# A change to a kernel

A Trainium2 kernel in Tile for eight cores. Each change is traced through the code before it is run; then its result is given, and at the end why.

## The inputs

From the reference program:

~~~python
kernel_name = 'mk_prb_d1_jaxref_r4_e9536c'
_drawn_inputs = setup_float32
def setup_float32(seed: int=0):
    np.random.seed(seed)
    _w = jnp.asarray
    def _L0_attn_setup():
        import jax, jax.numpy as jnp
        import numpy as np
        D_MODEL = 256
        N_HEADS = 16
        D_HEAD = D_MODEL // N_HEADS
        B, T = (2, 512)
        EPS = 1e-05
        key = jax.random.key(0)
        ks = jax.random.split(key, 5)
        s = 1.0 / np.sqrt(D_MODEL)
        return {'x': jax.random.normal(ks[0], (B, T, D_MODEL), dtype=jnp.float32), 'W_q': jax.random.normal(ks[1], (D_MODEL, D_MODEL), dtype=jnp.float32) * s, 'W_k': jax.random.normal(ks[2], (D_MODEL, D_MODEL), dtype=jnp.float32) * s, 'W_v': jax.random.normal(ks[3], (D_MODEL, D_MODEL), dtype=jnp.float32) * s, 'W_o': jax.random.normal(ks[4], (D_MODEL, D_MODEL), dtype=jnp.float32) * s, 'gn_weight': jnp.ones((D_MODEL,), dtype=jnp.float32), 'gn_bias': jnp.zeros((D_MODEL,), dtype=jnp.float32)}
    _L0_attn_in = _L0_attn_setup()
    def _L0_ffn_setup():
        import jax, jax.numpy as jnp
        import numpy as np
        D, H, O, E, TOPK = (256, 1024, 256, 8, 2)
        B, L = (2, 512)
        ROUTE_SCALE = 1.0
        key = jax.random.key(0)
        ks = jax.random.split(key, 7)
        gb = float(np.sqrt(6.0 / (E + D)))
        return {'x': jax.random.normal(ks[0], (B, L, D), dtype=jnp.float32), 'gate_w': jax.random.uniform(ks[1], (E, D), jnp.float32, -gb, gb), 'gate_b': jnp.zeros((E,), jnp.float32), 'w1': jax.random.normal(ks[2], (E, D, H), jnp.float32) * 0.02, 'b1': jnp.zeros((E, H), jnp.float32), 'w2': jax.random.normal(ks[3], (E, H, O), jnp.float32) * 0.02, 'b2': jnp.zeros((E, O), jnp.float32)}
    _L0_ffn_in = _L0_ffn_setup()
    _d = {'L0_attn_x': _L0_attn_in['x'], 'L0_attn_W_q': _L0_attn_in['W_q'], 'L0_attn_W_k': _L0_attn_in['W_k'], 'L0_attn_W_v': _L0_attn_in['W_v'], 'L0_attn_W_o': _L0_attn_in['W_o'], 'L0_attn_gn_weight': _L0_attn_in['gn_weight'], 'L0_attn_gn_bias': _L0_attn_in['gn_bias'], 'L0_ffn_gate_w': _L0_ffn_in['gate_w'], 'L0_ffn_gate_b': _L0_ffn_in['gate_b'], 'L0_ffn_w1': _L0_ffn_in['w1'], 'L0_ffn_b1': _L0_ffn_in['b1'], 'L0_ffn_w2': _L0_ffn_in['w2'], 'L0_ffn_b2': _L0_ffn_in['b2']}
    _x0 = _d['L0_attn_x']
    _d['L0_attn_x'] = jax.random.normal(jax.random.fold_in(jax.random.key(0), 1), (4, 1024, 256), dtype=_x0.dtype)
    del _x0
    return _d
def setup_float32(seed=0):
    import zlib
    import numpy as np
    out = dict(_drawn_inputs(seed))
    spreads = {'L0_attn_gn_weight': (1.0, 0.2),
     'L0_attn_gn_bias': (0.0, 0.1),
     'L0_ffn_gate_b': (0.0, 0.721),
     'L0_ffn_b1': (0.0, 0.474),
     'L0_ffn_b2': (0.0, 0.1)}
    factors = {}
    for name, (base, spread) in spreads.items():
        noise = np.random.default_rng([zlib.crc32(name.encode()), seed]).standard_normal(out[name].shape)
        drawn = base * np.exp(spread * noise) if base else spread * noise
        out[name] = jnp.asarray(drawn.astype(out[name].dtype))
    for name, factor in factors.items():
        out[name] = (out[name] * factor).astype(out[name].dtype)
    return out
def setup_inputs():
    return {k: jnp.asarray(v).astype(jnp.bfloat16) for k, v in setup_float32(0).items()}
~~~

## The kernel

This version passes the check below.

~~~python
import math
from contextlib import ExitStack
import ml_dtypes
import numpy as np
from concourse import bass, mybir
from concourse.libnrt import PhysicalAddress, logical_to_physical_core_id, get_dma_mask_from_physical
BF = mybir.dt.bfloat16
F32 = mybir.dt.float32
OP = mybir.AluOpType
ACTF = mybir.ActivationFunctionType
ET = mybir.EngineType
EPS = 1e-5
NE, H = 8, 1024
def input_shard_spec():
    return {"L0_attn_x": (("core_a", "core_b"), "hbm", None)}
def _tables():
    h = np.arange(16)
    lng = np.log(1.0 - 2.0 ** (-5.0 - h.astype(np.float64)))
    p = np.arange(128)
    f = {}
    hp = np.stack([p // 16, 8 + p // 16], 1)
    f["lng"] = lng[hp]
    f["nlng"] = -lng[hp]
    tok = (np.arange(4)[None, :] * 128 + p[:, None]).astype(np.float64)
    f["dktok"] = np.exp(-tok[:, :, None] * lng[None, None, :]).reshape(128, 64)
    f["par"] = np.stack([(p // 16) % 2 == 0, (p // 16) % 2 == 1], 1).astype(np.float64)
    bd = (p[:, None] // 16 == p[None, :] // 16).astype(np.float64)
    f["bd"] = bd
    f["sid"] = (np.arange(8)[None, :] * 128 + p[:, None]).astype(np.float64)
    f["bd32"] = bd / 32.0
    f["bdg"] = np.concatenate([bd * np.exp(512 * lng[hp[:, g]])[:, None] for g in range(2)], 1)
    off, cols, n = {}, [], 0
    for k, v in f.items():
        off[k] = (n, n + v.shape[1])
        n += v.shape[1]
        cols.append(v)
    fp = np.concatenate(cols, 1).astype(np.float32)
    b = {}
    b["ident"] = np.eye(128)
    b["caus"] = (p[:, None] <= p[None, :]).astype(np.float64)
    b["tri"] = (p[:, None] < p[None, :]).astype(np.float64)
    b["tokp"] = 2 * np.stack([np.stack([np.full(128, 128.0 * t), p], 1) for t in range(4)], 1).reshape(128, 8)
    boff, bcols, n = {}, [], 0
    for k, v in b.items():
        boff[k] = (n, n + v.shape[1])
        n += v.shape[1]
        bcols.append(v)
    return fp, off, np.concatenate(bcols, 1).astype(ml_dtypes.bfloat16), boff
def kernel(tc, ins, outs):
    nc = tc.nc
    ctx = ExitStack()
    with ctx:
        _body(ctx, tc, nc, ins, outs[0])
def _peer(arm, r):
    k = logical_to_physical_core_id(arm.logical - arm.logical % 8 + r, arm.node_id_4)
    pa = PhysicalAddress.from_phys(k, node_id=arm.node_id_4)
    return pa, get_dma_mask_from_physical(arm.pa.phys, pa.phys)
def _body(ctx, tc, nc, ins, out):
    fp, fo, bp, bo = _tables()
    cp = ctx.enter_context(tc.sbuf_pool(name="const", bufs=1))
    wk = ctx.enter_context(tc.sbuf_pool(name="work", bufs=3))
    ps = ctx.enter_context(tc.psum_pool(name="ps", bufs=1))
    F16 = mybir.dt.float16
    def bank(name, tag, shape=(128, 512), dt=F32):
        return ps.tile(list(shape), dt, name=name, tag=tag, bufs=2 if tag == "b" else 1)
    sin = cp.tile([128, 2, 128], BF, name="sin")
    ssend = cp.tile([128, 2, 128], BF, name="ssend")
    zsend = cp.tile([128, 2, 128], BF, name="zsend")
    stin = cp.tile([128, 4], F32, name="stin")
    st = cp.tile([128, 4], F32, name="st")
    gat = cp.tile([128, 4, 8, 256], BF, name="gat")
    ot = cp.tile([128, 4, 256], BF, name="ot")
    cc = ctx.enter_context(tc.collective(
        replica_groups=[list(range(8))], sems=6, shared_outs=[sin[:], stin[:], gat[:]]))
    ctx.enter_context(tc.manual_schedule(engines={ET.PE, ET.Activation, ET.DVE, ET.Pool, ET.SP}))
    fdr = nc.inline_tensor(fp, name="ftab")
    bdr = nc.inline_tensor(bp, name="btab")
    xs = cp.tile([128, 4, 256], BF, name="xs")
    xd = ins["L0_attn_x"][0].rearrange("(t p) d -> p t d", p=128)
    for i in range(2):
        nc.sync.dma_start(out=xs[:, 2 * i:2 * i + 2], in_=xd[:, 2 * i:2 * i + 2])
    cb = cp.tile([128, bp.shape[1]], BF, name="cb")
    nc.scalar.dma_start(out=cb[:], in_=bdr[:, :])
    vg = cp.tile([16, 128], BF, name="vg")
    nc.scalar.dma_start(out=vg[:], in_=ins["L0_ffn_gate_w"][:, :].rearrange("e (c p) -> (e c) p", p=128))
    wn = cp.tile([128, 4, 2, 256], BF, name="wn")
    gb = cp.tile([128, 8], BF, name="gb")
    cf = cp.tile([128, fp.shape[1]], F32, name="cf")
    def loadw(en, i):
        k = "L0_attn_W_" + "qkvo"[i]
        en.dma_start(out=wn[:, i], in_=ins[k][:, :].rearrange("(m p) d -> p m d", p=128))
    loadw(nc.sync, 1)
    loadw(nc.sync, 2)
    nc.scalar.dma_start(out=gb[:], in_=ins["L0_ffn_gate_b"][:].unsqueeze(0).to_broadcast([128, 8]))
    nc.scalar.preload_act_table_set("natural_log_exp_and_others")
    loadw(nc.scalar, 3)
    loadw(nc.sync, 0)
    nc.sync.dma_start(out=cf[:], in_=fdr[:, :])
    B = lambda k: cb[:, bo[k][0]:bo[k][1]]
    F = lambda k: cf[:, fo[k][0]:fo[k][1]]
    ident = B("ident")
    vn = cp.tile([128, 128], BF, name="vn")
    nc.vector.memzero(vn[:])
    it = cp.tile([128, 512], F32, name="it")
    dq = cp.tile([128, 2, 512], F32, name="dq")
    dk = cp.tile([128, 2, 512], F32, name="dk")
    iota8 = cp.tile([128, 8], F32, name="iota8")
    io2 = cp.tile([128, 1024], F16, name="io2")
    for k, r0, nr in [("L0_ffn_b1", 0, 64), ("L0_ffn_b2", 64, 16)]:
        nc.gpsimd.dma_start(out=vn[r0:r0 + nr, :], in_=ins[k][:, :].rearrange("e (c p) -> (e c) p", p=128))
    for k, r0 in [("L0_attn_gn_weight", 96), ("L0_attn_gn_bias", 98)]:
        nc.gpsimd.dma_start(out=vn[r0:r0 + 2, :], in_=ins[k][:].rearrange("(c p) -> c p", p=128))
    nc.gpsimd.iota(it[:], pattern=[[1, 512]], base=0, channel_multiplier=0, allow_small_or_imprecise_dtypes=True)
    nc.gpsimd.iota(iota8[:], pattern=[[1, 8]], base=0, channel_multiplier=0, allow_small_or_imprecise_dtypes=True)
    nc.gpsimd.iota(io2[:], pattern=[[2, 1024]], base=0, channel_multiplier=0, allow_small_or_imprecise_dtypes=True)
    w1 = cp.tile([128, NE, 2, H], BF, name="w1")
    w2 = cp.tile([128, NE, 8, 256], BF, name="w2")
    def loade(es):
        for e in es:
            nc.sync.dma_start(out=w1[:, e], in_=ins["L0_ffn_w1"][e].rearrange("(k p) h -> p k h", p=128))
            nc.sync.dma_start(out=w2[:, e], in_=ins["L0_ffn_w2"][e].rearrange("(c p) o -> p c o", p=128))
    loade(range(4))
    ones = cp.tile([128, 128], BF, name="ones")
    nc.vector.memset(ones[:], 1.0)
    eps = cp.tile([128, 1], F32, name="eps")
    nc.vector.memset(eps[:], EPS)
    M = cp.tile([128, 6, 8], BF, name="M")
    nc.vector.memzero(M[:])
    ge = cp.tile([128, 8, 9], F32, name="ge")
    nc.vector.memzero(ge[:])
    vp = cp.tile([128, 4, 8, 3, 16], BF, name="vp")
    nc.gpsimd.memzero(vp[:])
    nc.gpsimd.memzero(zsend[:])
    xg = cp.tile([128, 2, 1536], BF, name="xg")
    nc.gpsimd.memzero(xg[:, :, 1024:1536])
    yg = cp.tile([128, 2, 1536], BF, name="yg")
    nc.gpsimd.memzero(yg[:, :, 0:512])
    yes = []
    for i in range(2):
        yes.append(cp.tile([128, 2, 512], BF, name="ye%d" % i))
        nc.gpsimd.memzero(yes[i][:])
    wz = cp.tile([128, 512], BF, name="wz")
    nc.vector.memzero(wz[:])
    def warm(n, tag="y"):
        pw = bank("warm", tag)
        for _ in range(n):
            nc.tensor.matmul(pw[:], lhsT=wz[:, 0:128], rhs=wz[:], start=True, stop=True, skip_group_check=True)
    warm(6)
    bs = cp.tile([128, 4, 6], F32, name="bs")
    mv = cp.tile([128, 4, 2], F32, name="mv")
    rstd = cp.tile([128, 4], F32, name="rstd")
    xn = cp.tile([128, 4, 256], BF, name="xn")
    xT = cp.tile([128, 2, 512], BF, name="xT")
    xnT = cp.tile([128, 2, 512], BF, name="xnT")
    wT = cp.tile([128, 4, 2, 256], BF, name="wT")
    A_, V_ = nc.scalar.copy, nc.vector.tensor_copy
    def turn(src, dst, i, cpy):
        pt = bank("ptx", "b", (128, 2, 256), BF)
        for k in range(2):
            for t in range(2):
                nc.tensor.transpose(pt[:, k, t * 128:(t + 1) * 128], src[:, 2 * i + t, k * 128:(k + 1) * 128], ident)
        cpy(out=dst[:, :, i * 256:(i + 1) * 256], in_=pt[:])
    def turnw(i, tag):
        pt = bank("pt", tag, (128, 2, 256), BF)
        for m in range(2):
            for k in range(2):
                nc.tensor.transpose(pt[:, k, m * 128:(m + 1) * 128], wn[:, i, m, k * 128:(k + 1) * 128], ident)
        A_(out=wT[:, i], in_=pt[:])
    for t in range(4):
        nc.vector.bn_stats(out=bs[:, t], in_=xs[:, t])
    for t in range(4):
        nc.vector.bn_aggr(out=mv[:, t], in_=bs[:, t])
    pvg = bank("pvg", "s0", (128, 16), BF)
    turn(xs, xT, 0, A_)
    nc.tensor.transpose(pvg[:], vg[:], ident[0:16, 0:16])
    gwT = cp.tile([128, 8, 2], BF, name="gwT")
    A_(out=gwT[:], in_=pvg[:].rearrange("p (e k) -> p e k", k=2))
    turn(xs, xT, 1, V_)
    nc.scalar.activation(out=rstd[:], in_=mv[:, :, 1], func=ACTF.Ln, bias=eps[:])
    nc.scalar.activation(out=rstd[:], in_=rstd[:], func=ACTF.Exp, scale=-0.5)
    gw = gwT[:].rearrange("p e k -> p k e")
    pl = bank("pl", "y", (128, 5, 8))
    for k in range(2):
        nc.tensor.matmul(pl[:, 4], lhsT=ones[:], rhs=gw[:, k], start=k == 0, stop=k == 1)
    for t in range(4):
        for k in range(2):
            nc.tensor.matmul(pl[:, t], lhsT=xT[:, k, t * 128:(t + 1) * 128], rhs=gw[:, k], start=k == 0, stop=k == 1)
    def norm(t):
        nc.vector.tensor_scalar(out=xn[:, t], in0=xs[:, t], scalar1=mv[:, t, 0:1], scalar2=rstd[:, t:t + 1],
                                op0=OP.subtract, op1=OP.mult)
    def decay(g):
        nc.scalar.activation(out=dq[:, g], in_=it[:], func=ACTF.Exp, scale=F("lng")[:, g:g + 1])
        nc.scalar.activation(out=dk[:, g], in_=it[:], func=ACTF.Exp, scale=F("nlng")[:, g:g + 1])
    norm(0)
    decay(0)
    turnw(0, "s0")
    turnw(1, "s1")
    lg = cp.tile([128, 4, 8], F32, name="lg")
    lm = cp.tile([128, 4, 8], F32, name="lm")
    G = cp.tile([128, 8], F32, name="G")
    bc = lambda ap: ap.unsqueeze(2).to_broadcast([128, 4, 8])
    V_(out=G[:], in_=pl[:, 4])
    nc.vector.tensor_mul(out=lm[:], in0=G[:].unsqueeze(1).to_broadcast([128, 4, 8]), in1=bc(mv[:, :, 0]))
    norm(1)
    nc.vector.tensor_sub(out=lg[:], in0=pl[:, 0:4], in1=lm[:])
    turn(xn, xnT, 0, A_)
    norm(2)
    nc.vector.tensor_mul(out=lg[:], in0=lg[:], in1=bc(rstd[:]))
    norm(3)
    turn(xn, xnT, 1, A_)
    turnw(2, "s2")
    nc.vector.tensor_add(out=lg[:], in0=lg[:], in1=gb[:].unsqueeze(1).to_broadcast([128, 4, 8]))
    m8 = cp.tile([128, 4, 8], F32, name="m8")
    i8 = cp.tile([128, 4, 8], mybir.dt.uint16, name="i8")
    for t in range(4):
        nc.vector.max(out=m8[:, t], in_=lg[:, t])
    for t in range(4):
        nc.vector.max_index(out=i8[:, t], in_max=m8[:, t], in_values=lg[:, t])
    i8f = cp.tile([128, 8], F32, name="i8f")
    nc.vector.tensor_tensor(out=i8f[:, 0:8:2], in0=i8[:, :, 0], in1=i8[:, :, 1], op=OP.min)
    nc.vector.tensor_tensor(out=i8f[:, 1:8:2], in0=i8[:, :, 0], in1=i8[:, :, 1], op=OP.max)
    oh = cp.tile([128, 8, 8], F32, name="oh")
    gt = cp.tile([128, 8, 8], F32, name="gt")
    io_b = iota8[:].unsqueeze(1).to_broadcast([128, 8, 8])
    i8_b = i8f[:].unsqueeze(2).to_broadcast([128, 8, 8])
    nc.vector.tensor_tensor(out=oh[:], in0=io_b, in1=i8_b, op=OP.is_equal)
    Mp = cp.tile([128, 4, 8], BF, name="Mp")
    nc.vector.tensor_add(out=M[:, 1:5], in0=oh[:, 0:8:2], in1=oh[:, 1:8:2])
    nc.vector.tensor_tensor(out=gt[:], in0=io_b, in1=i8_b, op=OP.is_gt)
    nc.vector.tensor_add(out=Mp[:], in0=gt[:, 0:8:2], in1=gt[:, 1:8:2])
    ex = cp.tile([128, 4, 8], F32, name="ex")
    sm = cp.tile([128, 4], F32, name="sm")
    rt = cp.tile([128, 4, 10], BF, name="rt")
    tid = cp.tile([128, 8], F32, name="tid")
    prs = cp.tile([128, 8, 10], F32, name="prs")
    gm = cp.tile([128, 8, 8], F32, name="gm")
    gs = cp.tile([128, 8], F32, name="gs")
    PT = cp.tile([128, 8, 512], BF, name="PT")
    def gates():
        nc.vector.tensor_sub(out=ex[:], in0=lg[:], in1=bc(m8[:, :, 0]))
        nc.scalar.activation(out=ex[:], in_=ex[:], func=ACTF.Exp)
        nc.vector.reduce_sum(out=sm[:], in_=ex[:], axis=mybir.AxisListType.X)
        nc.vector.reciprocal(out=sm[:], in_=sm[:])
        V_(out=rt[:, :, 0:2], in_=B("tokp").rearrange("p (t s) -> p t s", s=2))
        nc.vector.tensor_mul(out=rt[:, :, 2:10], in0=ex[:], in1=bc(sm[:]))
        nc.vector.tensor_tensor(out=ge[:, :, 0:8], in0=F("sid").unsqueeze(2).to_broadcast([128, 8, 8]),
                                in1=pps[:, 0].unsqueeze(1).to_broadcast([128, 8, 8]), op=OP.is_ge)
    def slots():
        pr = bank("pr", "b", (128, 8, 10))
        for b in range(8):
            for t in range(4):
                nc.tensor.matmul(pr[:, b], lhsT=P[:, t, b * 128:(b + 1) * 128], rhs=rt[:, t], start=t == 0, stop=t == 3,
                                 skip_group_check=True)
        V_(out=prs[:], in_=pr[:])
        nc.vector.tensor_add(out=tid[:], in0=prs[:, :, 0], in1=prs[:, :, 1])
        nc.vector.tensor_sub(out=gm[:], in0=ge[:, :, 0:8], in1=ge[:, :, 1:9])
        nc.vector.tensor_mul(out=gm[:], in0=gm[:], in1=prs[:, :, 2:10])
        nc.vector.reduce_sum(out=gs[:], in_=gm[:], axis=mybir.AxisListType.X)
    def ptab(b):
        nc.vector.tensor_scalar(out=PT[:, b], in0=io2[:, 0:512], scalar1=tid[:, b:b + 1], scalar2=gs[:, b:b + 1],
                                op0=OP.is_equal, op1=OP.mult)
    qd = cp.tile([128, 2, 512], BF, name="qd")
    qp = cp.tile([128, 2, 4, 2, 128], BF, name="qp")
    kd = cp.tile([128, 2, 512], BF, name="kd")
    kt = cp.tile([128, 4, 256], BF, name="kt")
    pqk = {}
    def proj(i, g, tag):
        pq = pqk[i, g] = bank("pqk", tag)
        for k in range(2):
            nc.tensor.matmul(pq[:], lhsT=wT[:, i, k, g * 128:(g + 1) * 128], rhs=xnT[:, k], start=k == 0, stop=k == 1)
    def qout(g):
        nc.vector.scalar_tensor_tensor(out=qd[:, g], in0=pqk[0, g][:], scalar=0.25, in1=dq[:, g], op0=OP.mult, op1=OP.mult)
    def qpar(g):
        for par in range(2):
            nc.vector.tensor_scalar(
                out=qp[:, g, :, par], in0=qd[:, g].rearrange("p (c i) -> p c i", c=4),
                scalar1=F("par")[:, par:par + 1], scalar2=None, op0=OP.mult)
    def kout(g):
        nc.vector.tensor_mul(out=kd[:, g], in0=pqk[1, g][:], in1=dk[:, g])
    pkvs = {}
    kr = cp.tile([128, 4, 256], BF, name="kr")
    def kvproj(t, tag):
        pkv = bank("pkv", tag, (128, 2, 256))
        for k in range(2):
            nc.tensor.matmul(pkv[:], lhsT=xnT[:, k, t * 128:(t + 1) * 128], rhs=wT[:, 1:3, k, :], start=k == 0, stop=k == 1)
        A_(out=vp[:, t, :, 0:3:2, :], in_=pkv[:, 1].rearrange("p (r q d) -> p r q d", q=2, d=16))
        A_(out=kr[:, t], in_=pkv[:, 0])
        nc.gpsimd.tensor_mul(out=kt[:, t].rearrange("p (h d) -> p h d", h=16),
                             in0=kr[:, t].rearrange("p (h d) -> p h d", h=16),
                             in1=F("dktok")[:, t * 16:(t + 1) * 16].unsqueeze(2).to_broadcast([128, 16, 16]))
    proj(0, 0, "b")
    proj(1, 0, "b")
    proj(0, 1, "d")
    pp = bank("pp", "s3", (128, 6, 8))
    nc.tensor.matmul(pp[:], lhsT=B("tri"), rhs=M[:], start=True, stop=False, skip_group_check=True)
    for t in range(4):
        nc.tensor.matmul(pp[:, t + 2:6], lhsT=ones[:], rhs=M[:, t + 1:t + 2].to_broadcast([128, 4 - t, 8]),
                         start=False, stop=False, skip_group_check=True)
    for t in range(4):
        nc.tensor.matmul(pp[:, 0:5], lhsT=ones[:], rhs=Mp[:, t:t + 1].to_broadcast([128, 5, 8]),
                         start=False, stop=t == 3, skip_group_check=True)
    proj(1, 1, "y")
    for t in range(4):
        kvproj(t, "s%d" % (t % 3))
    pv = bank("pv", "s1", (128, 128), BF)
    nc.tensor.transpose(pv[:], vn[:], ident)
    vT = cp.tile([128, 128], F32, name="vT")
    pps = cp.tile([128, 6, 8], F32, name="pps")
    V_(out=pps[:], in_=pp[:])
    sl = cp.tile([128, 8], F32, name="sl")
    sd = cp.tile([128, 2, 4], F32, name="sd")
    slm = cp.tile([128, 4, 2, 8], F32, name="slm")
    nc.vector.tensor_mul(out=slm[:], in0=oh[:].rearrange("p (t s) e -> p t s e", s=2),
                         in1=pps[:, 1:5].unsqueeze(2).to_broadcast([128, 4, 2, 8]))
    nc.vector.reduce_sum(out=sl[:], in_=slm[:].rearrange("p t s e -> p (t s) e"), axis=mybir.AxisListType.X)
    nc.vector.scalar_tensor_tensor(out=sd[:, 0], in0=sl[:, 0:8:2], scalar=-1.0, in1=sl[:, 1:8:2], op0=OP.mult, op1=OP.subtract)
    nc.vector.tensor_sub(out=sd[:, 1], in0=sl[:, 1:8:2], in1=sl[:, 0:8:2])
    pgs = [bank("pg%d" % i, "s%d" % i) for i in range(4)]
    P = cp.tile([128, 4, 1024], BF, name="P")
    yT = cp.tile([128, 2, 512], BF, name="yT")
    P2 = yT[:].rearrange("p a b -> p (a b)")
    ad = wk.tile([128, 3, 1024], F16, name="ad", tag="hT", bufs=2)
    regs = cp.tile([1, 2, 8], mybir.dt.int32, name="regs")
    for t in range(3):
        if t == 1:
            A_(out=vT[:], in_=pv[:])
        nc.scalar.activation(out=ad[:, t], in_=io2[:], func=ACTF.Abs, bias=sd[:, 0, t:t + 1])
    for h in range(2):
        hs_ = slice(h * 512, h * 512 + 512)
        nc.vector.tensor_scalar(out=P[:, 3, hs_], in0=io2[:, hs_], scalar1=0.5, scalar2=sl[:, 6:7], op0=OP.mult, op1=OP.is_equal)
        nc.vector.tensor_scalar(out=P2[:, hs_], in0=io2[:, hs_], scalar1=0.5, scalar2=sl[:, 7:8], op0=OP.mult, op1=OP.is_equal)
        nc.vector.tensor_scalar(out=regs[:, h], in0=pps[0:1, 5 * h], scalar1=float(h), scalar2=1024.0 - 512 * h,
                                op0=OP.max, op1=OP.min)
        nc.vector.tensor_add(out=P[:, 3, hs_], in0=P[:, 3, hs_], in1=P2[:, hs_])
    clamp = "the vector engine clamps the loaded offsets to 0..1024 and counts to 1..512"
    srs = {}
    def counts(et, en):
        ns = nc.values_load_multi_w_load_instructions(regs[0:1, 1], engines=(et,), min_val=1, max_val=512,
                                                      skip_runtime_bounds_check_because=clamp)[1]
        srs[et] = [en.shape_register(e) for e in range(8)]
        for e in range(0, 8, 4):
            en.move_shape(srs[et][e:e + 4], [[(1, n)] for n in ns[e:e + 4]])
    def firsts(et, e0):
        return nc.values_load_multi_w_load_instructions(regs[0:1, 0, e0:8], engines=(et,), min_val=0, max_val=1024,
                                                        skip_runtime_bounds_check_because=clamp)[1]
    counts(ET.PE, nc.tensor)
    offs = [0] + list(firsts(ET.Pool, 1))
    for n_, t in enumerate((3, 0, 1, 2)):
        if t < 3:
            nc.vector.tensor_scalar(out=P[:, t], in0=ad[:, t], scalar1=sd[:, 1, t:t + 1], scalar2=None, op0=OP.is_equal)
        for i in range(4):
            nc.tensor.matmul(pgs[i][:], lhsT=xn[:, t, i % 2 * 128:(i % 2 + 1) * 128],
                             rhs=P[:, t, i // 2 * 512:(i // 2 + 1) * 512], start=n_ == 0, stop=n_ == 3)
    decay(1)
    counts(ET.Activation, nc.scalar)
    counts(ET.DVE, nc.vector)
    off7 = firsts(ET.DVE, 7)
    for g in range(2):
        qout(g)
        kout(g)
        qpar(g)
    for i in range(4):
        A_(out=xg[:, i % 2, i // 2 * 512:(i // 2 + 1) * 512], in_=pgs[i][:])
    S = cp.tile([128, 3, 2, 128], BF, name="S")
    def state(c):
        pu = bank("pu", "s%d" % ((c + 1) % 4), (128, 2, 128))
        for g in range(2):
            for j in range(c + 1):
                nc.tensor.matmul(pu[:, g], lhsT=kt[:, j, g * 128:(g + 1) * 128],
                                 rhs=vp[:, j, 4 * g:4 * g + 4, 0:3:2, :], start=j == 0, stop=j == c)
        if c < 3:
            nc.vector.tensor_mul(out=S[:, c], in0=pu[:], in1=F("bd").unsqueeze(1).to_broadcast([128, 2, 128]))
        else:
            nc.vector.tensor_mul(out=ssend[:], in0=pu[:], in1=F("bdg").rearrange("p (g n) -> p g n", g=2))
    hTs, xes = {}, {}
    def stage(e):
        if e:
            xes[e] = wk.tile([128, 2, 512], BF, name="xe", tag="xe", bufs=3)
            nc.gpsimd.tensor_copy(out=xes[e][:], in_=xg[:, :, bass.ds(offs[e], 512)])
        else:
            xes[e] = xg
    cyc = [0]
    def unit(e, c, tag="b", act=None):
        sr, xe = {k: v[e] for k, v in srs.items()}, xes[e]
        if e not in hTs:
            hTs[e] = wk.tile([128, 8, 512], BF, name="hT", tag="hT", bufs=2)
        hT = hTs[e]
        ph = bank("ph", tag)
        for k in range(2):
            nc.tensor.matmul(ph[:].shape_from_register(sr[ET.PE]), lhsT=w1[:, e, k, c * 128:(c + 1) * 128],
                             rhs=xe[:, k, 0:512].shape_from_register(sr[ET.PE]),
                             start=k == 0, stop=k == 1)
        bias = vT[:, e * 8 + c:e * 8 + c + 1]
        if (c % 2 == 0) if act is None else act:
            s_ = sr[ET.Activation]
            nc.scalar.activation(out=hT[:, c].shape_from_register(s_), in_=ph[:].shape_from_register(s_),
                                 func=ACTF.Relu, bias=bias)
        else:
            s_ = sr[ET.DVE]
            nc.vector.tensor_scalar(out=hT[:, c].shape_from_register(s_), in0=ph[:].shape_from_register(s_),
                                    scalar1=bias, scalar2=0.0, op0=OP.add, op1=OP.max)
    pyg = {}
    def down(e, m, cs, act=None):
        sr, hT = {k: v[e] for k, v in srs.items()}, hTs[e]
        if m not in pyg:
            pyg[m] = bank("pyg", "y" if e < 4 or m == 0 else "d")
        py_ = pyg[m]
        for c in cs:
            nc.tensor.matmul(py_[:].shape_from_register(sr[ET.PE]), lhsT=w2[:, e, c, m * 128:(m + 1) * 128],
                             rhs=hT[:, c].shape_from_register(sr[ET.PE]), start=c == 0, stop=c == 7)
        if 7 not in cs:
            return
        del pyg[m]
        bias = vT[:, 64 + e * 2 + m:65 + e * 2 + m]
        ye = yes[e % 2] if e else yg
        onact = m == 0 or act is True
        s_ = sr[ET.Activation if onact else ET.DVE]
        dst, src = ye[:, m, 0:512].shape_from_register(s_), py_[:].shape_from_register(s_)
        if onact:
            nc.scalar.activation(out=dst, in_=src, func=ACTF.Identity, bias=bias)
        else:
            nc.vector.tensor_scalar(out=dst, in0=src, scalar1=bias, scalar2=None, op0=OP.add)
        if m and e < 7:
            put(e)
        if e == 7:
            V_(out=yg[:, m, bass.ds(off7[0], 512)], in_=ye[:, m])
    ring = ("b", "b", "s0", "s1", "s2", "s3")
    def both(e, extra=(), act=None, tags=("b",)):
        extra = list(extra)
        for c in range(8):
            unit(e, c, tags[cyc[0] % len(tags)], act)
            cyc[0] += 1
            if extra:
                extra.pop(0)()
            down(e - 1, c // 4, range(c % 4 * 2, c % 4 * 2 + 2), act)
        for f in extra:
            f()
    def put(e):
        if e:
            nc.gpsimd.tensor_copy(out=yg[:, :, bass.ds(offs[e], 512)], in_=yes[e % 2][:])
    ysb = cp.tile([128, 2, 2], F32, name="ysb")
    ybs = cp.tile([128, 2, 6], F32, name="ybs")
    pys, As = {}, {}
    def score(g, h):
        tl = [bank("psc%d" % r, "s%d" % r, (128, 2, 2, 128)) for r in range(4)]
        for cc_ in range(2):
            c = 2 * h + cc_
            for r in range(4):
                nc.tensor.matmul(tl[r][:, cc_], lhsT=kd[32 * r:32 * r + 32, g, c * 128:(c + 1) * 128],
                                 rhs=qp[32 * r:32 * r + 32, g, c], start=True, stop=True)
        def out_(r):
            A = wk.tile([128, 2, 2, 128], BF, name="A", tag="A%d" % r, bufs=2)
            nc.vector.tensor_mul(out=A[:].rearrange("p a b c -> p (a b) c"), in0=tl[r][:].rearrange("p a b c -> p (a b) c"),
                                 in1=B("caus").unsqueeze(1).to_broadcast([128, 4, 128]))
            As[g, h, r] = A
        return [lambda r=r: out_(r) for r in range(4)]
    def begin(g):
        py = pys[g] = bank("py", "d")
        nc.tensor.matmul(py[:], lhsT=wz[:, 0:128], rhs=qd[:, g], start=True, stop=False, skip_group_check=True)
        for c in range(1, 4):
            nc.tensor.matmul(py[:, c * 128:(c + 1) * 128], lhsT=S[:, c - 1, g], rhs=qd[:, g, c * 128:(c + 1) * 128],
                             start=False, stop=False, skip_group_check=True)
    def attend(g, h):
        py = pys[g]
        for cc_ in range(2):
            c = 2 * h + cc_
            for par in range(2):
                for r in range(4):
                    nc.tensor.matmul(py[32 * r:32 * r + 32, c * 128:(c + 1) * 128],
                                     lhsT=vp[:, c, 4 * g + r].rearrange("p s d -> p (s d)")[:, par * 16:par * 16 + 32],
                                     rhs=As[g, h, r][:, cc_, par], start=False, stop=False, skip_group_check=True)
    def inter(g):
        py = pys[g]
        nc.tensor.matmul(py[:], lhsT=sin[:, g], rhs=qd[:, g], start=False, stop=True, skip_group_check=True)
        A_(out=yT[:, g], in_=py[:])
        nc.vector.bn_stats(out=ybs[:, g], in_=py[:])
        nc.vector.bn_aggr(out=ysb[:, g], in_=ybs[:, g])
        V_(out=st[:, 2 * g:2 * g + 1], in_=ysb[:, g, 0:1])
        nc.vector.scalar_tensor_tensor(out=st[:, 2 * g + 1:2 * g + 2], in0=ysb[:, g, 0:1], scalar=ysb[:, g, 0:1],
                                       in1=ysb[:, g, 1:2], op0=OP.mult, op1=OP.add)
    state(3)
    for arm in tc.SwitchCoreId([ET.Pool], n=128):
        me = arm.logical % 8
        pa, mask = _peer(arm, me ^ 1)
        cc.remote_dma(sin[:], (ssend if me % 2 == 0 else zsend)[:], remote_sem=cc.sems[0],
                      pid=pa.pnc, routing_id=pa.rid, dma_engine_mask=mask)
        cc.wait_inc(cc.sems[0], bin(mask).count("1"), acquire=[sin[:]])
    nc.gpsimd.memzero(w1[:, 4, 0, 0:2])
    loade(range(4, 8))
    stage(0)
    stage(1)
    state(0)
    unit(0, 0, act=True)
    state(1)
    unit(0, 1, act=True)
    state(2)
    unit(0, 2, act=True)
    begin(0)
    ev = score(0, 0)
    for f in ev:
        f()
    for c in range(3, 8):
        unit(0, c, act=True)
    stage(2)
    both(1, act=True)
    attend(0, 0)
    for f in score(0, 1):
        f()
    stage(3)
    both(2, act=True)
    attend(0, 1)
    inter(0)
    for f in score(1, 0):
        f()
    begin(1)
    stage(4)
    both(3, act=True)
    attend(1, 0)
    for f in score(1, 1):
        f()
    stage(5)
    both(4, act=True)
    attend(1, 1)
    inter(1)
    for arm in tc.SwitchCoreId([ET.Pool], n=128):
        me = arm.logical % 8
        pa, mask = _peer(arm, me ^ 1)
        cc.remote_dma(stin[:], st[:], remote_sem=cc.sems[1], pid=pa.pnc, routing_id=pa.rid, dma_engine_mask=mask)
        cc.wait_inc(cc.sems[1], bin(mask).count("1"), acquire=[stin[:]])
    stage(6)
    gates()
    slots()
    turnw(3, "s0")
    both(5, [lambda b=b: ptab(b) for b in range(4)], tags=ring)
    stage(7)
    st2 = cp.tile([128, 4], F32, name="st2")
    hs = cp.tile([128, 2, 2], F32, name="hs")
    a_ = cp.tile([128, 2], F32, name="a_")
    b_ = cp.tile([128, 2], F32, name="b_")
    yn = cp.tile([128, 2, 512], BF, name="yn")
    def heads():
        nc.vector.tensor_add(out=st2[:], in0=st[:], in1=stin[:])
        pst = bank("pst", ring[cyc[0] % 6], (128, 4))
        cyc[0] += 1
        nc.tensor.matmul(pst[:], lhsT=F("bd32"), rhs=st2[:], start=True, stop=True)
        V_(out=hs[:], in_=pst[:].rearrange("p (g s) -> p g s", g=2))
    def scales():
        nc.vector.tensor_mul(out=a_[:], in0=hs[:, :, 0], in1=hs[:, :, 0])
        nc.vector.tensor_sub(out=a_[:], in0=hs[:, :, 1], in1=a_[:])
        nc.scalar.activation(out=a_[:], in_=a_[:], func=ACTF.Ln, bias=eps[:])
        nc.scalar.activation(out=a_[:], in_=a_[:], func=ACTF.Exp, scale=-0.5)
    def shifts():
        nc.vector.tensor_mul(out=a_[:], in0=a_[:], in1=vT[:, 96:98])
        nc.vector.tensor_mul(out=b_[:], in0=hs[:, :, 0], in1=a_[:])
        nc.vector.tensor_sub(out=b_[:], in0=vT[:, 98:100], in1=b_[:])
    def normed(g):
        nc.vector.tensor_scalar(out=yn[:, g], in0=yT[:, g], scalar1=a_[:, g:g + 1], scalar2=b_[:, g:g + 1],
                                op0=OP.mult, op1=OP.add)
    both(6, [lambda b=b: ptab(b) for b in range(4, 8)] + [heads, scales], tags=ring)
    for c, f in zip(range(8), [shifts, lambda: normed(0), lambda: normed(1)] + [lambda: 0] * 5):
        unit(7, c, ring[cyc[0] % 6])
        cyc[0] += 1
        f()
        down(6, c // 4, range(c % 4 * 2, c % 4 * 2 + 2))
    pos = [bank("pfin%d" % t, "s%d" % t, (128, 256)) for t in range(4)]
    for t in range(4):
        for g in range(2):
            nc.tensor.matmul(pos[t][:], lhsT=yn[:, g, t * 128:(t + 1) * 128], rhs=wT[:, 3, g], start=g == 0, stop=False)
    for m in range(2):
        down(7, m, range(8))
    warm(4, "b")
    ys = cp.tile([128, 8, 256], BF, name="ys")
    for b in range(0, 8, 2):
        pt = bank("pty", "b", (128, 2, 256), BF)
        for j in range(2):
            for m in range(2):
                nc.tensor.transpose(pt[:, j, m * 128:(m + 1) * 128], yg[:, m, (b + j) * 128:(b + j + 1) * 128], ident)
        (A_ if b % 4 else V_)(out=ys[:, b:b + 2], in_=pt[:])
    for t in range(4):
        for b in range(8):
            nc.tensor.matmul(pos[t][:], lhsT=PT[:, b, t * 128:(t + 1) * 128], rhs=ys[:, b], start=False, stop=b == 7)
        nc.vector.tensor_add(out=ot[:, t], in0=pos[t][:], in1=xs[:, t])
    of = out[:, :, :].flatten_outer_dims().rearrange("(r t p) o -> p t r o", t=4, p=128)
    for arm in tc.SwitchCoreId([ET.Pool, ET.SP], n=128):
        me = arm.logical % 8
        if me:
            pa, mask = _peer(arm, 0)
            for t in range(4):
                cc.remote_dma(gat[:, t, me], ot[:, t], remote_sem=cc.sems[2 + t], pid=pa.pnc, routing_id=pa.rid,
                              dma_engine_mask=mask)
        else:
            for t in range(4):
                nc.sync.dma_start(out=of[:, t, 0], in_=ot[:, t])
                inc = 0
                for r in range(1, 8):
                    k = logical_to_physical_core_id(arm.logical + r, arm.node_id_4)
                    inc += bin(get_dma_mask_from_physical(k, arm.pa.phys)).count("1")
                cc.wait_inc(cc.sems[2 + t], inc, acquire=[gat[:, t]])
                nc.sync.dma_start(out=of[:, t, 1:8], in_=gat[:, t, 1:8])
~~~

## The check

Each version is built for the chip and then run in the instruction-level simulator with its race detector on. The run must end, and the outputs must be finite and agree with the reference within bounds. A version can fail by a data race, a semaphore race, a deadlock, NaN or inf, wrong values, a read of memory that it has not written, or a refusal by the build. The simulator fills memory that was never written with NaN and refuses most reads of bytes that still belong to an earlier tile. Tile gives a tile its slot at its first write; tiles of one tag take their slots in the order in which the code first writes them, while other ready work may be reordered; a deadlock over slots is found when the kernel is built.

## Change 1, to the kernel above

~~~diff
--- before.py
+++ after.py
@@ -192,7 +192,6 @@
         nc.scalar.activation(out=dq[:, g], in_=it[:], func=ACTF.Exp, scale=F("lng")[:, g:g + 1])
         nc.scalar.activation(out=dk[:, g], in_=it[:], func=ACTF.Exp, scale=F("nlng")[:, g:g + 1])
     norm(0)
-    decay(0)
     turnw(0, "s0")
     turnw(1, "s1")
     lg = cp.tile([128, 4, 8], F32, name="lg")
@@ -209,6 +208,7 @@
     norm(3)
     turn(xn, xnT, 1, A_)
     turnw(2, "s2")
+    decay(0)
     nc.vector.tensor_add(out=lg[:], in0=lg[:], in1=gb[:].unsqueeze(1).to_broadcast([128, 4, 8]))
     m8 = cp.tile([128, 4, 8], F32, name="m8")
     i8 = cp.tile([128, 4, 8], mybir.dt.uint16, name="i8")
@@ -290,7 +290,6 @@
                              in1=F("dktok")[:, t * 16:(t + 1) * 16].unsqueeze(2).to_broadcast([128, 16, 16]))
     proj(0, 0, "b")
     proj(1, 0, "b")
-    proj(0, 1, "d")
     pp = bank("pp", "s3", (128, 6, 8))
     nc.tensor.matmul(pp[:], lhsT=B("tri"), rhs=M[:], start=True, stop=False, skip_group_check=True)
     for t in range(4):
@@ -299,9 +298,10 @@
     for t in range(4):
         nc.tensor.matmul(pp[:, 0:5], lhsT=ones[:], rhs=Mp[:, t:t + 1].to_broadcast([128, 5, 8]),
                          start=False, stop=t == 3, skip_group_check=True)
+    for t in range(4):
+        kvproj(t, "s%d" % (t % 3))
+    proj(0, 1, "d")
     proj(1, 1, "y")
-    for t in range(4):
-        kvproj(t, "s%d" % (t % 3))
     pv = bank("pv", "s1", (128, 128), BF)
     nc.tensor.transpose(pv[:], vn[:], ident)
     vT = cp.tile([128, 128], F32, name="vT")
@@ -355,15 +355,14 @@
     counts(ET.Activation, nc.scalar)
     counts(ET.DVE, nc.vector)
     off7 = firsts(ET.DVE, 7)
-    for g in range(2):
-        qout(g)
-        kout(g)
-        qpar(g)
+    qout(0)
+    kout(0)
+    qpar(0)
     for i in range(4):
         A_(out=xg[:, i % 2, i // 2 * 512:(i // 2 + 1) * 512], in_=pgs[i][:])
     S = cp.tile([128, 3, 2, 128], BF, name="S")
     def state(c):
-        pu = bank("pu", "s%d" % ((c + 1) % 4), (128, 2, 128))
+        pu = bank("pu", "ydbb"[c], (128, 2, 128))
         for g in range(2):
             for j in range(c + 1):
                 nc.tensor.matmul(pu[:, g], lhsT=kt[:, j, g * 128:(g + 1) * 128],
@@ -425,16 +424,6 @@
         if e == 7:
             V_(out=yg[:, m, bass.ds(off7[0], 512)], in_=ye[:, m])
     ring = ("b", "b", "s0", "s1", "s2", "s3")
-    def both(e, extra=(), act=None, tags=("b",)):
-        extra = list(extra)
-        for c in range(8):
-            unit(e, c, tags[cyc[0] % len(tags)], act)
-            cyc[0] += 1
-            if extra:
-                extra.pop(0)()
-            down(e - 1, c // 4, range(c % 4 * 2, c % 4 * 2 + 2), act)
-        for f in extra:
-            f()
     def put(e):
         if e:
             nc.gpsimd.tensor_copy(out=yg[:, :, bass.ds(offs[e], 512)], in_=yes[e % 2][:])
@@ -473,7 +462,8 @@
         py = pys[g]
         nc.tensor.matmul(py[:], lhsT=sin[:, g], rhs=qd[:, g], start=False, stop=True, skip_group_check=True)
         A_(out=yT[:, g], in_=py[:])
-        nc.vector.bn_stats(out=ybs[:, g], in_=py[:])
+    def stats(g):
+        nc.vector.bn_stats(out=ybs[:, g], in_=yT[:, g])
         nc.vector.bn_aggr(out=ysb[:, g], in_=ybs[:, g])
         V_(out=st[:, 2 * g:2 * g + 1], in_=ysb[:, g, 0:1])
         nc.vector.scalar_tensor_tensor(out=st[:, 2 * g + 1:2 * g + 2], in0=ysb[:, g, 0:1], scalar=ysb[:, g, 0:1],
@@ -487,52 +477,21 @@
         cc.wait_inc(cc.sems[0], bin(mask).count("1"), acquire=[sin[:]])
     nc.gpsimd.memzero(w1[:, 4, 0, 0:2])
     loade(range(4, 8))
-    stage(0)
-    stage(1)
-    state(0)
-    unit(0, 0, act=True)
-    state(1)
-    unit(0, 1, act=True)
-    state(2)
-    unit(0, 2, act=True)
-    begin(0)
-    ev = score(0, 0)
-    for f in ev:
-        f()
-    for c in range(3, 8):
-        unit(0, c, act=True)
-    stage(2)
-    both(1, act=True)
-    attend(0, 0)
-    for f in score(0, 1):
-        f()
-    stage(3)
-    both(2, act=True)
-    attend(0, 1)
-    inter(0)
-    for f in score(1, 0):
-        f()
-    begin(1)
-    stage(4)
-    both(3, act=True)
-    attend(1, 0)
-    for f in score(1, 1):
-        f()
-    stage(5)
-    both(4, act=True)
-    attend(1, 1)
-    inter(1)
-    for arm in tc.SwitchCoreId([ET.Pool], n=128):
-        me = arm.logical % 8
-        pa, mask = _peer(arm, me ^ 1)
-        cc.remote_dma(stin[:], st[:], remote_sem=cc.sems[1], pid=pa.pnc, routing_id=pa.rid, dma_engine_mask=mask)
-        cc.wait_inc(cc.sems[1], bin(mask).count("1"), acquire=[stin[:]])
-    stage(6)
-    gates()
-    slots()
-    turnw(3, "s0")
-    both(5, [lambda b=b: ptab(b) for b in range(4)], tags=ring)
-    stage(7)
+    ring = ("b", "b", "s0", "s1", "s2", "s3")
+    def slot(i, act=None, tag="b"):
+        e, c = i // 8, i % 8
+        if c == 5 and e < 7:
+            stage(e + 1)
+        if e < 8:
+            unit(e, c, tag, act)
+        if e:
+            down(e - 1, c // 4, range(c % 4 * 2, c % 4 * 2 + 2), act)
+    def swap():
+        for arm in tc.SwitchCoreId([ET.Pool], n=128):
+            me = arm.logical % 8
+            pa, mask = _peer(arm, me ^ 1)
+            cc.remote_dma(stin[:], st[:], remote_sem=cc.sems[1], pid=pa.pnc, routing_id=pa.rid, dma_engine_mask=mask)
+            cc.wait_inc(cc.sems[1], bin(mask).count("1"), acquire=[stin[:]])
     st2 = cp.tile([128, 4], F32, name="st2")
     hs = cp.tile([128, 2, 2], F32, name="hs")
     a_ = cp.tile([128, 2], F32, name="a_")
@@ -556,12 +515,61 @@
     def normed(g):
         nc.vector.tensor_scalar(out=yn[:, g], in0=yT[:, g], scalar1=a_[:, g:g + 1], scalar2=b_[:, g:g + 1],
                                 op0=OP.mult, op1=OP.add)
-    both(6, [lambda b=b: ptab(b) for b in range(4, 8)] + [heads, scales], tags=ring)
-    for c, f in zip(range(8), [shifts, lambda: normed(0), lambda: normed(1)] + [lambda: 0] * 5):
-        unit(7, c, ring[cyc[0] % 6])
-        cyc[0] += 1
+    stage(0)
+    state(0)
+    qout(1)
+    kout(1)
+    state(1)
+    state(2)
+    nxt = [0]
+    def run(n, act=None, tags=("b",)):
+        for _ in range(n):
+            i = nxt[0]
+            a = act if act is None or isinstance(act, bool) else act[i % len(act)]
+            slot(i, a, tags[i % len(tags)])
+            nxt[0] += 1
+    run(2, True)
+    begin(0)
+    for f in score(0, 0):
         f()
-        down(6, c // 4, range(c % 4 * 2, c % 4 * 2 + 2))
+    qpar(1)
+    run(7, True)
+    attend(0, 0)
+    for f in score(0, 1):
+        f()
+    run(6, True)
+    run(1, False)
+    attend(0, 1)
+    inter(0)
+    for f in score(1, 0):
+        f()
+    begin(1)
+    run(6, True)
+    stats(0)
+    run(1, False)
+    attend(1, 0)
+    for f in score(1, 1):
+        f()
+    run(6, True)
+    run(1, False)
+    attend(1, 1)
+    inter(1)
+    stats(1)
+    run(1, True)
+    swap()
+    third = (True, False, True, True, False, True, True, False)
+    gates()
+    run(4, True)
+    slots()
+    turnw(3, "s0")
+    work = [lambda b=b: ptab(b) for b in range(8)]
+    for _ in range(8):
+        run(1, third, ring)
+        work.pop(0)()
+    for f in (heads, scales, shifts, lambda: normed(0), lambda: normed(1)):
+        run(1, third, ring)
+        f()
+    run(64 - nxt[0], third, ring)
     pos = [bank("pfin%d" % t, "s%d" % t, (128, 256)) for t in range(4)]
     for t in range(4):
         for g in range(2):
~~~

### Trace

1. Hunks in order.
 - `decay(0)` moves from after `norm(0)` to after `turnw(2, "s2")`: Activation writes to `dq[:, 0]` and `dk[:, 0]`.
 - `proj(0, 1, "d")` and `proj(1, 1, "y")` move behind the `kvproj` loop: banks "d", "y", "s0" to "s2".
 - The loop `qout/kout/qpar` over g shrinks to g = 0; g = 1 moves later: `qd`, `kd`, `qp`.
 - `state(c)` changes tag from `"s%d" % ((c + 1) % 4)` to `"ydbb"[c]`.
 - `both` is removed; `slot`, `run`, `swap` and `nxt` replace it.
 - `inter` loses its statistics; `stats(g)` reads `yT` instead of `py`.
 - The main sequence is rewritten: `stage`, `state`, `run`, `score`, `attend`, `gates`, `slots`, `ptab`, `heads` and the rest in a new order.

2. `decay(0)`. It reads `it` (Pool iota) and `F("lng")`, both written earlier. Its readers are `qout(0)` and `kout(0)`, which come much later in the code. Does anything between read `dq[:, 0]`? Among the lines between are router arithmetic, `gates` definitions, `proj`, `kvproj`, `decay(1)` and the P build; none of the lines between does. This one closes.

3. `proj` against `kvproj`. The PE now runs `kvproj(0..3)` on s0, s1, s2, s0. `kvproj(3, "s0")` needs the two Activation reads of `kvproj(0)`, which stand earlier in Activation's order. `pv` on s1 needs the reads of `kvproj(1)`, also earlier. `proj(0, 1, "d")` is the first tile of "d". `proj(1, 1, "y")` follows `pl`, whose DVE reads into `G` and `lg` are earlier. No cycle here. After this stretch the "y" bank holds `pqk[1, 1]` and "d" holds `pqk[0, 1]`. Their only readers are `nc.vector.tensor_mul(out=kd[:, g], in0=pqk[1, g][:], ...)` in `kout(1)` and the `scalar_tensor_tensor` in `qout(1)`.

4. `state(3)`, the first call. Tag `"ydbb"[3]` is "b" with two slots. These hold `pqk[0, 0]` and `pqk[1, 0]`, read by `qout(0)` and `kout(0)`. Both stand before `state(3)` on DVE and wait only on the projections and `decay(0)`. The PE gets a slot, the eight matmuls run, and DVE writes `ssend`. Bytes: (128, 2, 128) fp32 is 1 KiB per partition, so the tile fits one 2 KiB bank.

5. `state(0)`, called after `stage(0)`. Tag `"ydbb"[0]` is "y", which has one buffer (`bufs=2 if tag == "b" else 1`). When is the "y" bank free? Its tile `pqk[1, 1]` is released after its last accessor, `kout(1)`. The code order is `state(0)`, `qout(1)`, `kout(1)`, `state(1)`, `state(2)`. So at `state(0)` the release has not been issued on DVE. DVE's order from here is:
 - `nc.vector.tensor_mul(out=S[:, 0], in0=pu[:], ...)`, inside `state(0)`;
 - `qout(1)`;
 - `kout(1)`.
 The first needs `pu` written by the PE. The PE's first matmul into `pu` needs bank "y", which needs `kout(1)`. `kout(1)` stands behind the first on the same engine. The Trainium skill states that VectorE's queue is strict FIFO, so `kout(1)` cannot pass the waiting multiply once they are queued in this order.

6. Could the scheduler put `kout(1)` ahead of the multiply? Its inputs `pqk[1, 1]` and `dk[:, 1]` are ready by then, so a free reordering would resolve the cycle. The kernel, however, enters `tc.manual_schedule(engines={ET.PE, ET.Activation, ET.DVE, ET.Pool, ET.SP})`, which names DVE and PE. By its name and list it keeps these engines in the code's order. The exact rule of that call is not in the printed lines. The order of the surrounding code is clearly placed by hand for these queues, and the text before the change releases "y" and "d" before any later tile asks for them.

7. Could `pu` take another bank, or share the bank with `pqk[1, 1]`? Tag "y" gives one slot, and first writes in a tag keep code order: `pqk[1, 1]` first, then `pu`. The (128, 512) fp32 projection fills the whole 2 KiB bank, and `pu` is a separate tile. Neither way out exists.

8. `state(1)` and `state(2)`. Tag "d" for `state(1)` needs `qout(1)`, which by then stands earlier on DVE; that would be sound. `state(2)` on "b" follows `state(3)` and shares with units; its DVE read is earlier than the units that need the slot. Only c = 0 has its releasing reader behind it.

9. The new `slot` arithmetic. `run(2)` covers i = 0, 1; `run(7)` ends at 8; 6 + 1 ends at 15; 6 + 1 ends at 22; 6 + 1 ends at 29; one more is i = 30. `run(4)` gives 31 to 34, then 8 and 5 reach 47, and `run(64 - nxt[0])` runs 48 to 63. For i = 5, e = 0, `stage(1)` precedes `unit(1, 0)` at i = 8. For i = 61, e = 7, `stage` is skipped. Every unit and every down share for experts 0 to 6 is emitted; `down(7, m, range(8))` remains at the tail.

10. Tag "d" later. `begin(0)` opens `py` after `state(1)` is read, `inter(0)` reads it on Activation, and `begin(1)` follows. `down` takes "d" only for e >= 4 with m = 1, from i = 44, after `inter(1)` near i = 29. No clash.

11. `stats(g)`. It reads `yT[:, g]`, written by `A_(out=yT[:, g], in_=py[:])` in `inter(g)`, and earlier used as `P2`, whose readers are done. The bf16 rounding shifts the mean and variance only slightly. `swap` follows `stats(1)` and sends all four columns of `st`. Order and bytes are sound.

12. `qpar(1)` after `score(0, 0)` writes `qp[:, 1]`, first read by `score(1, 0)` much later. `begin(0)` reads `qd[:, 0]` and `S`, written earlier. `heads` uses `cyc[0] % 6` with `cyc` still 0, giving tag "b"; its DVE read follows at once.

13. Weighing. The remaining places close. One cycle is left: PE `state(0)` waits for bank "y", that waits for DVE `kout(1)`, that waits behind the DVE multiply of `state(0)`, that waits for PE. In code order it holds on every run, before any output is produced, and slot deadlocks are found at build. The only way past it is a scheduler that hoists `kout(1)` despite `manual_schedule`. The forecast is a deadlock.

Verdict before the run: it deadlocks (chance of passing: 9 in 100).

### Result

The version deadlocked.

~~~text
concourse.bass_interp.DeadlockException: Deadlock detected!
Tile pu_783 (needed by I-784, InstMatmult from kernel.py::368) is waiting for a slot of tag 'y' of pool 'ps' (bufs=1); all of that tag's slots are held by pqk_348.
If the tiles on a line above must be live at the same time, raise bufs= for their tag or give some of them another tag.
Core 0, ins I-785, InstMatmult from kernel.py::368 deadlocked waiting for instruction I-784, InstMatmult from kernel.py::368 to start in instruction I-785
Core 0, ins I-786, InstTensorTensor from kernel.py::371 deadlocked waiting for instruction I-785, InstMatmult from kernel.py::368 to complete in instruction I-786
Core 0, ins I-786, InstTensorTensor from kernel.py::371 deadlocked waiting for instruction I-784, InstMatmult from kernel.py::368 to complete in instruction I-786
Core 0, ins I-787, InstTensorScalarPtr from kernel.py::272 deadlocked waiting for instruction I-786, InstTensorTensor from kernel.py::371 to start in instruction I-787
Core 0, ins I-788, InstTensorTensor from kernel.py::279 deadlocked waiting for instruction I-787, InstTensorScalarPtr from kernel.py::272 to start in instruction I-788
Core 0, ins I-790, InstMatmult from kernel.py::368 deadlocked waiting for instruction I-785, InstMatmult from kernel.py::368 to start in instruction I-790
Core 0, ins I-793, InstMatmult from kernel.py::368 deadlocked waiting for instruction I-791, InstMatmult from /op
~~~

## Trying a fix

Step 5 found this: pu_783 is the tile of `state(0)`, pqk_348 is `pqk[1, 1]` in "y", I-786 is the multiply into `S[:, 0]`, and I-787 and I-788 are `qout(1)` and `kout(1)`. The two must precede `state(0)`; "d" for `state(1)` is then released too.

~~~diff
--- before.py
+++ after.py
@@ -517,7 +517,7 @@
                                 op0=OP.mult, op1=OP.add)
     stage(0)
-    state(0)
     qout(1)
     kout(1)
+    state(0)
     state(1)
     state(2)
~~~

`qout(1)` and `kout(1)` need only the projections and `decay(1)`, all earlier, so DVE frees "d" and "y" before the PE asks for them. No tile or byte is added. `begin(0)` still follows all three states. A fault hidden later, in the slots of "hT" or "d" or in the statistics from bf16 `yT`, is the risk; a recount of the 64 slots finds none. Chance of passing: 88 in 100.

The patched version passed the check.

The patched version passed, which confirms that `qout(1)` and `kout(1)` ahead of `state(0)` end the deadlock; it was not run on a chip. It cures the fault, and gives up only the change's placing of `state(0)` before those two. "The two must precede `state(0)`" asks too much: only `kout(1)` reads the tile in "y", so only it must precede `state(0)`, and `qout(1)`, which reads the tile in "d", need only precede `state(1)`. Even that holds only while c = 0 keeps "y": a tag whose earlier readers all stand before it, such as "b", is another place to mend. Nor need DVE free the banks "before the PE asks for them": the PE may ask first and wait, since the two DVE instructions no longer stand behind one that waits for the PE's result.

## Why change 1 failed

The deciding rule, from the code and the message, is that on an in-order queue the last reader of a one-buffer tag's tile must not stand behind an instruction that waits, directly or through another engine, on the next tile of that tag. DVE keeps the code's order, since `tc.manual_schedule` lists it. In the original kernel `kout(1)` stood before every `state` call, and `state(0)` used "s1".

On a chip. The build stops while the instructions are being ordered, so no program exists and nothing reaches a chip.

The trace in hindsight. The forecast of the trace was right, by the right cause, and step 5 decided it. The run counts in step 9 recompute, and the first use of "d" by `down`, i = 44, also holds.

Step 6 rested on a rule of `manual_schedule` that is not printed; the message settles it, since the two DVE instructions wait to start in code order. Step 8's claim that `state(1)` on "d" is sound is borne out by the patched version, which keeps that tag behind `qout(1)`. The trace named no second fault, and the run showed none.

To carry over. When a change moves a tile to another tag or delays a reader on manually ordered queues, check for each new tile that every access to the tile whose slot it takes stands earlier in its queue than any instruction that waits, directly or through another engine, on the new tile. With one buffer that is the tag's previous tile.
